# A change to a kernel

A Trainium2 kernel in raw Bass. Each change is traced through the code before it is run; then its result is given, and at the end why.

## The inputs

From the reference program:

~~~python
kernel_name = 'mk_xattn_ffn_d1_seqx_r4_c53b2c'
~~~

The reference program's inputs, by name, type and shape:

~~~text
x: float32 [4, 512, 512]
ctx_512: float32 [4, 512, 128]
L0_xattn_Wq: float32 [128, 128]
L0_xattn_Wk: float32 [128, 128]
L0_xattn_gamma_raw: float32 []
L0_ffn_w_gate: float32 [2048, 512]
L0_ffn_w_up: float32 [2048, 512]
L0_ffn_w_down: float32 [512, 2048]
~~~

## The kernel

This version passes the check below. Parts that the changes do not touch are left out, as marked.

~~~python
from contextlib import ExitStack
import concourse.bass as bass
from concourse import mybir
P = 128
F32 = mybir.dt.float32
F16 = mybir.dt.float16
I32 = mybir.dt.int32
I16 = mybir.dt.int16
I8 = mybir.dt.int8
U8 = mybir.dt.uint8
ALU = mybir.AluOpType
ACT = mybir.ActivationFunctionType
AX = mybir.AxisListType
BIG = 3.0e38
# ... lines 15 to 17 left out
def build(nc, x, ctx_h, Wq, Wk, gamma_raw, w_gate, w_up, w_down, out):
    B, N, D = x.shape
    DM = ctx_h.shape[2]
    F = w_gate.shape[0]
    NT = N // P
    KD = D // P
    KF = F // P
    HF = F // 2
    TILES = B * NT
    GROUP = 2048
    K_TOP = max(1, int(N * TOP_K_RATIO))
    SIM_SCALE = 1.0 / (float(DM // HEADS) ** 0.5 * HEADS)
# ... lines 30 to 32 left out
    ROUNDS = 4
# ... lines 34 to 36 left out
    assert NT == 4 and DM == P and F == 2048 and N == D == 512
    with ExitStack() as stack:
# ... lines 39 to 42 left out
        def sem(name):
            return stack.enter_context(nc.semaphore(name))
        X = sb("X", [P, B, NT, D])
        C = sb("C", [P, B, NT, DM])
        WgT = sb("WgT", [P, F // P, KD, P], F16)
        WuT = sb("WuT", [P, F // P, KD, P], F16)
        WdT = sb("WdT", [P, KF, D], F16)
# ... lines 50 to 71 left out
        junk_c = sb("junk_c", [P, NT, N], I8)
        junk_x = sb("junk_x", [P, 2, N], I8)
# ... lines 74 to 76 left out
        hT = sb("hT", [P, N])
        GT = sb("GT", [P, N])
        ROWS = [sb(f"rows{k}", [P, NT, N]) for k in range(2)]
        SIG = sb("sig", [P, NT, N])
        mask = sb("mask", [P, N])
        qx = sb("qx", [P, NT, D], F16)
# ... lines 83 to 85 left out
        bns = sb("bns", [P, NT, 6])
# ... lines 87 to 89 left out
        sd, nthr, thr_t, cs, c_fin, off, thr, ptmp = (srch[:, k, :] for k in range(8))
# ... lines 91 to 96 left out
        sumx, ssx, amx, var_x, rr, m_x, dx, amf, qsx = (xs[:, k, :] for k in range(9))
# ... lines 98 to 109 left out
        G = ps("G", [P, HF])
        U = ps("U", [P, HF])
        DN = ps("DN", [P, 512])
        AT = ps("AT", [P, 512])
        SIM = ps("SIM", [P, 512])
        TR = ps("TR", [P, 512])
        def at_bank(a, j):
            return (TR, AT, SIM, TR if a else DN)[j]
        place_t = place[:, :].unsqueeze(1).to_broadcast([P, NT, 8])
        def rounds_to(a):
            return ROUNDS * a + sum(k < a for k in ACT_LAST)
        def down_bank(i):
            return (DN, AT, SIM, TR)[i % NT] if i >= TILES - NT else DN
        def last_bank(c):
# ... lines 124 to 133 stand in the diff
        s_ctx2 = [sem(f"s_ctx2_{k}") for k in range(2)]
        s_xin = [sem(f"s_xin{k}") for k in range(B)]
        s_win = [[sem(f"s_win{w}_{g}") for g in range(4)] for w in range(3)]
        s_const = sem("s_const")
        s_wabs_act = sem("s_wabs_act")
# ... lines 139 to 153 left out
        sim_psum = sem("sim_psum")
        sim_ready = sem("sim_ready")
        tanh_ready = sem("tanh_ready")
# ... lines 157 to 160 left out
        simstat = sem("simstat")
        thr_act = sem("thr_act")
        thr_dve = sem("thr_dve")
        cnt_act = sem("cnt_act")
        miss_ready = sem("miss_ready")
        flag_psum = sem("flag_psum")
        a_ready = sem("a_ready")
        w_ready = sem("w_ready")
# ... lines 169 to 174 stand in the diff
        qx_ready = sem("qx_ready")
        xqT_ready = [sem(f"xqT_ready{k}") for k in range(NT)]
        g_psum = sem("g_psum")
        u_psum = sem("u_psum")
        u_first = sem("u_first")
        silu_done = sem("silu_done")
        mul_done = sem("mul_done")
# ... lines 182 to 201 left out
        def _(sp):
# ... lines 203 to 206 left out
            def w_load(w, src, g):
                if w < 2:
                    sp.dma_start(STAGE[w][:, g * GROUP:(g + 1) * GROUP].rearrange("p (c d) -> p c d", d=D),
# ... lines 210 to 214 left out
            def x_load(b):
                sp.dma_start(X[:, b], x[b].rearrange("(t p) d -> p t d", p=P)).then_inc(s_xin[b], 16)
# ... lines 217 to 247 left out
            def store(i):
                sp.wait_ge(final_done, i + 1)
                b, t = divmod(i, NT)
                sp.dma_start(out[b, t * P:(t + 1) * P, :], X[:, b, t, :]).then_inc(s_out, 16)
            def store_last(c):
                sp.wait_ge(final_half, c + 1)
                f = slice(c * D // 2, (c + 1) * D // 2)
                sp.dma_start(out[B - 1, N - P:N, f], X[:, B - 1, NT - 1, f]).then_inc(s_out, 16)
# ... lines 256 to 269 left out
        def _(pe):
# ... lines 271 to 273 left out
            def pre(a):
# ... lines 275 to 278 left out
                if a >= 2:
                    pe.wait_ge(x1_ready, NT * (a - 1))
# ... lines 281 to 285 left out
                    pe.wait_ge(s_msb, 1)
                pe.wait_ge(hT_ready, a + 1)
                nc.tensor.matmul(AT[:, :], M[:, :], hT[:, :], start=True, stop=True).then_inc(gt_psum, 1)
            def sims(a, *js):
                for j in js:
# ... lines 291 to 299 stand in the diff
                                     start=True, stop=True).then_inc(sim_psum, 1)
            def a_self(j):
# ... lines 302 to 311 stand in the diff
            def a_transposed(j):
                pe.wait_ge(a_ready, NT)
                for s in range(NT):
                    last = nc.tensor.matmul(at_bank(0, j)[:, s * P:(s + 1) * P], SIG[:, s, j * P:(j + 1) * P],
                                            identf[:, :], start=False, stop=(s == NT - 1))
                last.then_inc(aT_psum, 1)
            def a_transposes(a, *js):
                pe.wait_ge(a_ready, NT * a + NT)
                for j in js:
                    if j == 1 and a + 1 < B:
                        pe.wait_ge(GT_ready, a + 2)
                    if j == 0:
                        pe.wait_ge(x1_ready, NT * a)
# ... lines 325 to 331 stand in the diff
                        last = nc.tensor.transpose(at_bank(a, j)[:, s * P:(s + 1) * P], SIG[:, s, j * P:(j + 1) * P],
                                                   identf[:, :])
                    last.then_inc(aT_psum, 1)
            def miss_total(a):
                pe.wait_ge(miss_ready, a + 1)
                pe.wait_ge(GT_ready, min(a + 2, B))
                if a:
                    pe.wait_ge(x1_ready, NT * a - 2)
# ... lines 340 to 346 stand in the diff
                i, hs = divmod(u, 2)
                b, t = divmod(i, NT)
                if hs == 0:
                    pe.wait_ge(xqT_ready[t], 16 * (b + 1))
# ... lines 351 to 357 stand in the diff
                        last = nc.tensor.matmul(G[:, c * 512:(c + 1) * 512], xqT[:, t, k, :],
                                                WgT[:, 4 * n:4 * n + 4, k, :], start=(k == 0), stop=(k == KD - 1))
                last.then_inc(g_psum, 1)
# ... lines 361 to 367 stand in the diff
                for c in range(2):
                    n = 2 * hs + c
                    for k in range(KD):
                        last = nc.tensor.matmul(U[:, c * 512:(c + 1) * 512], xqT[:, t, k, :],
                                                WuT[:, 4 * n:4 * n + 4, k, :], start=(k == 0), stop=(k == KD - 1))
# ... lines 373 to 375 left out
            def down(i, hs):
                if hs == 0:
                    pe.wait_ge(hqT_ready[i % 2], 16 * (i // 2 + 1))
                if hs == 0:
# ... lines 380 to 385 left out
                    else:
                        pe.wait_ge(x1_ready, NT * B)
# ... lines 388 to 392 left out
            def down_last(c):
                i = TILES - 1
                pe.wait_ge(silu_done, 2 * TILES) if c else pe.wait_ge(x1_ready, NT * B)
                for k in range(KF):
                    if c == 0 and k in (0, KF // 2):
                        pe.wait_ge(hqT_last[k // (KF // 2)], 16)
                    last = nc.tensor.matmul(last_bank(c), hqT[:, i % 2, k, :],
                                            WdT[:, k, c * D // 2:(c + 1) * D // 2],
                                            start=(k == 0), stop=(k == KF - 1))
                last.then_inc(down_half, 1)
            def w_total(w):
# ... lines 404 to 407 left out
                if w == 2:
                    pe.wait_ge(x1_ready, NT)
                nc.tensor.matmul(DN[:, 0:4], onesf[:, :], wsum[:, w, :], start=True, stop=True).then_inc(s_wtot, 1)
            pe.wait_ge(s_const, 1)
            for k in range(WARM):
                nc.tensor.matmul(G[:, 0:P], onesf[:, :], onesf[:, :], start=True, stop=True)
            pe.wait_ge(s_const, 5)
            pre(0); m_product(); pre_g(0); sims(0, 0); sims(0, 1); sims(0, 2); sims(0, 3); w_total(0); pre(1); pre_g(1)
            sims(1, 0); sims(1, 1); sims(1, 2); sims(1, 3); w_total(1); miss_total(0); a_self(0)
            a_self(1); a_self(2); a_self(3); a_transposed(0); a_transposed(1); a_transposed(2); a_transposed(3); pre(2); pre_g(2); sims(2, 0); warm(8, 0)
            warm(8, 1); gate(0); up(0); miss_total(1); sims(2, 1); gate(1); w_total(2); sims(2, 2); sims(2, 3)
            a_transposes(1, 0); up(1); a_transposes(1, 1); gate(2); a_transposes(1, 2); a_transposes(1, 3); up(2)
            gate(3); up(3); pre(3); gate(4); up(4); gate(5); up(5); down(0, 0); gate(6); up(6); down(0, 1)
            gate(7); up(7); pre_g(3); gate(8); sims(3, 0); miss_total(2); sims(3, 1); up(8); sims(3, 2); gate(9)
            down(1, 0); down(1, 1); sims(3, 3); up(9); gate(10); up(10); gate(11); up(11); a_transposes(2, 0)
# ... lines 423 to 432 left out
        def _(act):
            A = nc.scalar.activation
            def evac_hT(a):
                act.wait_ge(ctxT_psum, a + 1)
                if a:
                    act.wait_ge(sim_psum, NT * a)
                A(hT[:, :], AT[:, :], ACT.Copy).then_inc(hT_ready, 1)
            def evac_GT(a):
                act.wait_ge(gt_psum, a + 1)
                A(GT[:, :], AT[:, :], ACT.Copy).then_inc(GT_ready, 1)
            def sims(a, *js):
                for j in js:
                    act.wait_ge(sim_psum, NT * a + j + 1)
                    if a >= 2 and j == 0:
                        act.wait_ge(qx_ready, NT * (a - 1))
# ... lines 448 to 459 stand in the diff
                    act.wait_ge(cnt_act, NT * rounds_to(a))
# ... lines 461 to 467 stand in the diff
                    act.wait_ge(x1_ready, NT * a + j + 1)
                    A(ROWS[a % 2][:, j, :], X[:, a, j, :], ACT.Identity, bias=sumx[:, j:j + 1],
                      scale=-float(D)).then_inc(xc_ready, 1)
            def x_squares(a, *js):
                for j in js:
                    act.wait_ge(x1_ready, NT * a + j + 1)
                    if NT * a + j >= 2:
                        act.wait_ge(ssx_ready, NT * a + j - 1)
                    A(junk_x[:, j % 2, :], X[:, a, j, :], ACT.Square, bias=sumx[:, j:j + 1], scale=-float(D),
                      accum_out=ssx[:, j:j + 1]).then_inc(ssx_ready, 1)
            def silu(u):
                i, hs = divmod(u, 2)
                b, t = divmod(i, NT)
                if u % (2 * NT) == 0:
                    act.wait_ge(xcoef, b + 1)
                act.wait_ge(g_psum, u + 1)
                if u >= 2:
                    act.wait_ge(mul_done, u - 1)
                A(sg[:, u % 2, :], G[:, :], ACT.Silu, scale=gsc[:, b % 2, t:t + 1]).then_inc(silu_done, 1)
            def squares(i):
                act.wait_ge(mul_done, 2 * i + 2)
                if i:
                    act.wait_ge(ssh_ready, i)
                if i >= 4:
                    act.wait_ge(hcoef, i - 3)
                A(junk_h[:, :], h[:, i % 2, :], ACT.Square, accum_out=ssh[:, i % 4:i % 4 + 1]).then_inc(ssh_ready, 1)
            def w_abs(w, *groups):
                for g in groups:
                    act.wait_ge(s_win[w][g], 16)
                    if w:
                        act.wait_ge(s_wabs_act, n_act[w - 1])
                    if w == 2:
                        act.wait_ge(s_wt[0][g], 16)
                    A(junk_w[w][:, g, :], STAGE[w][:, g * GROUP:(g + 1) * GROUP], ACT.Abs,
                      accum_out=wsum[:, w, g:g + 1]).then_inc(s_wabs_act, 1)
            def w_round(w, *groups):
                for g in groups:
                    act.wait_ge(s_wscale, w + 1)
                    A(QUANT[w][:, g].bitcast(I16),
                      STAGE[w][:, g * GROUP:(g + 1) * GROUP].rearrange("p (s f) -> p s f", s=2),
                      ACT.Copy, scale=ws[:, w:w + 1]).then_inc(s_wi, 1)
            def gamma_tanh():
                act.wait_ge(s_gamin, 16)
                A(gam[:, 1:2], gam[:, 0:1], ACT.Tanh, scale=0.5).then_inc(s_gam, 1)
            def m_copy():
# ... lines 513 to 519 stand in the diff
            w_round(1, 0); w_round(1, 1); counts(1, 0, 0); counts(1, 0, 1); w_round(1, 2); counts(1, 1, 0)
            counts(1, 1, 1); w_round(1, 3); counts(1, 2, 0); counts(1, 2, 1); centre(0, 0); x_squares(0, 0)
            centre(0, 1); x_squares(0, 1); centre(0, 2); x_squares(0, 2); counts(1, 3, 0); evac_hT(2)
# ... lines 523 to 541 stand in the diff
        def _(dve):
# ... lines 543 to 550 stand in the diff
                last.then_inc(simstat, 1)
            def x_stats(a, *js):
                if js[0] == 0:
                    dve.wait_ge(s_xin[a], 16)
                    if a:
                        dve.wait_ge(ln_done, a)
                for j in js:
                    V.bn_stats(bnx[:, j, :], X[:, a, j, :])
                dve.drain()
                for j in js:
                    last = V.bn_aggr(mvx[:, j, :], bnx[:, j, :])
# ... lines 562 to 568 stand in the diff
                dve.drain()
            def rank(a, j):
                if a in ACT_LAST:
                    rank_signs(a, j)
# ... lines 573 to 582 stand in the diff
            def note_misses(a):
                if a in ACT_LAST:
                    V.tensor_scalar(off, cs, 0.5, N / 2 - AIM, ALU.mult, ALU.add)
                    V.scalar_tensor_tensor(c_fin, m8[:, :, 0], -1.0, nthr, ALU.mult, ALU.is_equal)
                    dve.drain()
                    V.tensor_tensor(miss[:, :], off, off, ALU.mult)
# ... lines 589 to 597 left out
            def threshold(a):
                V.tensor_tensor(pick[:, :, :], place_t, off.unsqueeze(2).to_broadcast([P, NT, 8]), ALU.is_equal)
                dve.drain()
                V.tensor_tensor(pick[:, :, :], pick[:, :, :], m8[:, :, :], ALU.mult)
                dve.drain()
                V.tensor_reduce(thr, pick[:, :, :], AX.X, ALU.add)
                dve.drain()
# ... lines 605 to 611 stand in the diff
                    dve.wait_ge(w_ready, NT * (a - 1) + j + 1) if a else dve.wait_ge(lnx_ready[j], 1)
                    dve.wait_ge(aT_psum, NT * a + j + 1)
                    V.scalar_tensor_tensor(X[:, a, j, :], at_bank(a, j)[:, :], 1.0, X[:, a, j, :], ALU.mult, ALU.add,
# ... lines 615 to 621 stand in the diff
                dve.drain()
                V.tensor_scalar(amf[:, c], amx[:, c], D * Q_EPS * (LN_EPS * RMS_EPS) ** 0.5, 1.0 / 127.0,
                                ALU.max, ALU.mult)
                dve.drain()
                V.reciprocal(qsx[:, c], amf[:, c]).then_inc(qsx_ready, len(js))
            def general_path(a):
                dve.wait_ge(flag_psum, a + 1)
                V.tensor_reduce(flag[0:1, 0:1], AT[0:1, 0:NT], AX.X, ALU.add)
# ... lines 630 to 640 stand in the diff
                    V.tensor_tensor(hi, dl, hi, ALU.add)
                    dve.drain()
                    with dve.Fori(0, BISECTIONS):
                        V.tensor_scalar(dl, lo, 0.5, None, ALU.mult)
                        dve.drain()
# ... lines 646 to 652 stand in the diff
                        V.tensor_scalar(dr, c, float(K_TOP), None, ALU.is_lt)
                        dve.drain()
                        V.copy_predicated(lo, up.bitcast(I32), mid)
# ... lines 656 to 665 stand in the diff
                    V.tensor_scalar(off, c_fin, float(K_TOP - 8), float(K_TOP - 1), ALU.max, ALU.min)
                    dve.drain()
                    V.tensor_scalar(off, off, AIM, None, ALU.subtract)
                    dve.drain()
                    V.tensor_tensor(pick[:, :, :], place_t, off.unsqueeze(2).to_broadcast([P, NT, 8]), ALU.is_equal)
# ... lines 671 to 673 left out
                    V.tensor_reduce(thr, pick[:, :, :], AX.X, ALU.add)
                    dve.drain()
            def mul(u):
                i, hs = divmod(u, 2)
                dve.wait_ge(silu_done, u + 1)
# ... lines 679 to 682 left out
                V.tensor_tensor(h[:, i % 2, hs * HF:(hs + 1) * HF], U[:, :], sg[:, u % 2, :],
                                ALU.mult).then_inc(mul_done, 1)
            def h_absmax(i):
                dve.wait_ge(mul_done, 2 * i + 2)
                V.tensor_reduce(amh[:, i % 4:i % 4 + 1], h[:, i % 2, :], AX.X, ALU.max, apply_absolute_value=True)
            def last_mul(c):
                i, u = TILES - 1, 2 * TILES - 1
                if c == 0:
                    dve.wait_ge(silu_done, u + 1)
# ... lines 692 to 694 left out
                m = V.tensor_tensor(h[:, i % 2, HF + c * 512:HF + (c + 1) * 512], U[:, c * 512:(c + 1) * 512],
                                    sg[:, u % 2, c * 512:(c + 1) * 512], ALU.mult)
                if c == 1:
                    m.then_inc(mul_done, 1)
            def last_absmax(q):
                i = TILES - 1
                f = (slice(0, HF), slice(HF, HF + 512), slice(HF + 512, F))[q]
                dve.drain()
                V.tensor_reduce(aml[:, q:q + 1], h[:, i % 2, f], AX.X, ALU.max, apply_absolute_value=True)
            def last_floor():
                V.tensor_copy(aml[:, 3:4], hfl[:, (B - 1) % 2, NT - 1:NT])
            def last_scale():
                i, c = TILES - 1, slice((TILES - 1) % 4, (TILES - 1) % 4 + 1)
                dve.wait_ge(hcoef, i - 3)
                dve.drain()
                V.tensor_reduce(amh[:, c], aml[:, :], AX.X, ALU.max)
# ... lines 711 to 714 left out
            def last_round(hs):
                i, f = TILES - 1, slice(hs * HF, (hs + 1) * HF)
# ... lines 717 to 724 left out
            def h_scale(i):
                b, t = divmod(i, NT)
                c = slice(i % 4, i % 4 + 1)
# ... lines 728 to 734 left out
            def final(i):
# ... lines 736 to 738 left out
                V.scalar_tensor_tensor(X[:, b, t, :], down_bank(i)[:, :], dh[:, i % 4:i % 4 + 1], X[:, b, t, :],
                                       ALU.mult, ALU.add).then_inc(final_done, 1)
            def final_last(c):
                i, f = TILES - 1, slice(c * D // 2, (c + 1) * D // 2)
# ... lines 743 to 745 left out
                V.scalar_tensor_tensor(X[:, B - 1, NT - 1, f], last_bank(c), dh[:, i % 4:i % 4 + 1],
                                       X[:, B - 1, NT - 1, f], ALU.mult, ALU.add).then_inc(final_half, 1)
            def w_scale(w):
                dve.wait_ge(s_wtot, w + 1)
                V.tensor_reduce(wm[:, w:w + 1], DN[:, 0:4], AX.X, ALU.add)
                dve.drain()
                V.tensor_scalar(wm[:, w:w + 1], wm[:, w:w + 1], 1.0 / (F * D), Q_EPS, ALU.mult, ALU.max)
                dve.drain()
                V.reciprocal(ws[:, w:w + 1], wm[:, w:w + 1]).then_inc(s_wscale, 1)
            def w_abs(w, *groups):
                for g in groups:
                    dve.wait_ge(s_win[w][g], 16)
                    V.tensor_reduce(wsum[:, w, g:g + 1], STAGE[w][:, g * GROUP:(g + 1) * GROUP], AX.X, ALU.add,
                                    apply_absolute_value=True).then_inc(s_wabs_dve, 1)
# ... lines 760 to 773 left out
            w_abs(0, 0); sim_stats(0, 0, 1); sim_stats(0, 2, 3); w_abs(0, 2); w_abs(0, 3); w_scale(0); w_quant(0, 0)
# ... lines 775 to 801 left out
        def _(pool):
            G_ = nc.gpsimd
# ... lines 804 to 806 left out
            G_.memset(onesf[:, :], 1.0).then_inc(s_const, 1)
            G_.memset(identf[:, :], 0.0)
            for k, v in enumerate((-0.5, 0.5)):
                G_.memset(halfc[:, k:k + 1], v)
            for k in range(8):
                G_.memset(place[:, k:k + 1], 3.5 - k)
            pool.drain()
            G_.affine_select(out=identf[:, :], in_=identf[:, :], compare_op=ALU.not_equal, fill=1.0,
                             base=0, pattern=[[-1, P]], channel_multiplier=1).then_inc(s_const, 4)
            def gamma_coef():
                pool.wait_ge(s_gam, 1)
                G_.tensor_scalar(gam[:, 2:3], gam[:, 1:2], 0.125, 0.125, ALU.mult, ALU.add)
                G_.tensor_scalar(gam[:, 3:4], gam[:, 1:2], -0.5, 0.5, ALU.mult, ALU.add)
                G_.tensor_scalar(gam[:, 4:5], gam[:, 1:2], 0.5, -0.5, ALU.mult, ALU.add)
                pool.drain()
            def sigmoids(a, *js):
                for j in js:
                    pool.wait_ge(tanh_ready, NT * a + j + 1)
                    G_.tensor_scalar(SIG[:, j, :], SIG[:, j, :], gam[:, 2:3], gam[:, 2:3],
                                     ALU.mult, ALU.add).then_inc(sig_ready, 1)
            def first_threshold(a, p):
                js = slice(2 * p, 2 * p + 2)
                pool.wait_ge(simstat, 2 * a + p + 1)
                if a - 1 in ACT_LAST:
                    pool.wait_ge(miss_ready, a)
                G_.tensor_tensor(sd[:, js], mvs[:, js, 1], bc(root, 2), ALU.pow)
                pool.drain()
                G_.tensor_scalar(ptmp[:, js], sd[:, js], -START_Z, 0.0, ALU.mult, ALU.add)
                pool.drain()
                G_.tensor_tensor(nthr[:, js], ptmp[:, js], mvs[:, js, 0], ALU.subtract).then_inc(thr_act, 1)
            def update(a, r, p):
                js = slice(2 * p, 2 * p + 2)
                pool.wait_ge(cnt_act, NT * (rounds_to(a) + r) + 2 * p + 2)
                g = STEPS[r] / 2
                G_.tensor_scalar(ptmp[:, js], cs[:, js], N - 2 * AIM, g, ALU.add, ALU.mult)
                pool.drain()
                G_.tensor_tensor(ptmp[:, js], ptmp[:, js], sd[:, js], ALU.mult)
                pool.drain()
                last = G_.tensor_tensor(nthr[:, js], nthr[:, js], ptmp[:, js], ALU.subtract)
                if r < ROUNDS - 1 or a in ACT_LAST:
                    last.then_inc(thr_act, 1)
                else:
                    pool.drain()
                    G_.tensor_scalar(thr_t[:, js], nthr[:, js], -1.0, 0.0, ALU.mult, ALU.add).then_inc(thr_dve, 1)
            def ln_coef(a):
                pool.wait_ge(xstat, 2 * a + 2)
                G_.tensor_scalar(lnc[:, 3, :], mvx[:, :, 1], LN_EPS, 1.0, ALU.add, ALU.mult)
                pool.drain()
                G_.tensor_tensor(lnc[:, 0, :], lnc[:, 3, :], bc(rsq, NT), ALU.pow)
                pool.drain()
                G_.tensor_scalar(lnc[:, 1, :], lnc[:, 0, :], gam[:, 3:4], 1.0, ALU.mult, ALU.add)
                G_.tensor_scalar(lnc[:, 3, :], lnc[:, 0, :], gam[:, 4:5], 0.0, ALU.mult, ALU.add)
                pool.drain()
                G_.tensor_tensor(lnc[:, 2, :], lnc[:, 3, :], mvx[:, :, 0], ALU.mult).then_inc(ln_done, 1)
                pool.drain()
            def lnx(a, *js):
                for j in js:
                    m = G_.tensor_scalar(X[:, a, j, :], X[:, a, j, :], lnc[:, 1, j:j + 1], lnc[:, 2, j:j + 1],
                                         ALU.mult, ALU.add)
                    if a == 0:
                        m.then_inc(lnx_ready[j], 1)
            def add_a(a, *js):
                pool.drain()
# ... lines 870 to 875 stand in the diff
                pool.drain()
                G_.tensor_tensor(rr, var_x, bc(rsq, NT), ALU.pow)
                pool.drain()
                pool.wait_ge(qsx_ready, NT * a + NT)
                G_.tensor_tensor(m_x, rr, amx, ALU.mult)
                pool.drain()
                G_.tensor_scalar(dx, m_x, D * Q_EPS, 1.0 / (127.0 * D), ALU.max, ALU.mult)
                pool.drain()
                pool.wait_ge(s_wscale, 2)
                G_.tensor_scalar(gsc[:, a % 2, :], dx, wm[:, 0:1], 1.0 / UNIT, ALU.mult, ALU.mult)
                G_.tensor_scalar(usc[:, a % 2, :], dx, wm[:, 1:2], 1.0 / UNIT, ALU.mult, ALU.mult)
                pool.drain()
                G_.tensor_scalar(hfl[:, a % 2, :], usc[:, a % 2, :], 1.0 / (Q_EPS * RMS_EPS ** 0.5), 1.0,
                                 ALU.mult, ALU.mult)
                G_.tensor_tensor(su2[:, a % 2, :], usc[:, a % 2, :], usc[:, a % 2, :], ALU.mult).then_inc(xcoef, 1)
            def x_round(a, *js):
                for j in js:
                    pool.wait_ge(qsx_ready, NT * a + j + 1)
                    if a:
                        pool.wait_ge(xqT_ready[j], 16 * a)
                    G_.tensor_scalar(qx[:, j, :], ROWS[a % 2][:, j, :], qsx[:, j:j + 1], -UNIT,
                                     ALU.mult, ALU.mult).then_inc(qx_ready, 1)
            def d_coef(b):
                pool.wait_ge(xcoef, b + 1)
                pool.wait_ge(s_wscale, 3)
                G_.tensor_scalar(sud[:, b % 2, :], usc[:, b % 2, :], wm[:, 2:3], float(F) ** 0.5 / UNIT, ALU.mult, ALU.mult)
                pool.drain()
            def h_coef(i, n):
                b, t = divmod(i, NT)
                c, ts = slice(i % 4, i % 4 + n), slice(t, t + n)
                v, r, m = (hsc[:, 2 * k:2 * k + n] for k in range(3))
                pool.wait_ge(ssh_ready, i + n)
                G_.tensor_tensor(v, ssh[:, c], su2[:, b % 2, ts], ALU.mult)
                pool.drain()
                G_.tensor_scalar(v, v, F * RMS_EPS, 1.0, ALU.add, ALU.mult)
                pool.wait_ge(qh_ready, i + n)
                G_.tensor_tensor(m, amc[:, c], sud[:, b % 2, ts], ALU.mult)
                pool.drain()
                G_.tensor_tensor(r, v, bc(rsq, n), ALU.pow)
                pool.drain()
                if i + n > 4:
                    pool.wait_ge(final_done, i + n - 4)
                G_.tensor_tensor(dh[:, c], r, m, ALU.mult).then_inc(hcoef, n)
            def h_round(i):
                pool.wait_ge(qh_ready, i + 1)
                if i >= 2:
                    pool.wait_ge(hqT_ready[i % 2], 16 * (i // 2))
                G_.tensor_scalar(hq[:, i % 2, :], h[:, i % 2, :], qh[:, i % 4:i % 4 + 1], UNIT,
                                 ALU.mult, ALU.mult).then_inc(hq_ready, 1)
            gamma_coef(); first_threshold(0, 0); first_threshold(0, 1); update(0, 0, 0); update(0, 0, 1); update(0, 1, 0)
            update(0, 1, 1); update(0, 2, 0); update(0, 2, 1); update(0, 3, 0); update(0, 3, 1); ln_coef(0)
            lnx(0, 0); lnx(0, 1); lnx(0, 2); lnx(0, 3); sigmoids(0, 0); sigmoids(0, 1); sigmoids(0, 2)
            sigmoids(0, 3); first_threshold(1, 0); first_threshold(1, 1); update(1, 0, 0); update(1, 0, 1)
            update(1, 1, 0); update(1, 1, 1); update(1, 2, 0)
            update(1, 2, 1); ln_coef(1); update(1, 3, 0); x_round(0, 0); update(1, 3, 1); lnx(1, 0); lnx(1, 1)
            lnx(1, 2); x_round(0, 1); x_round(0, 2); x_round(0, 3); x_coef(0); lnx(1, 3); sigmoids(1, 0)
# ... lines 932 to 947 stand in the diff
        "L0_ffn_w_down"]
def kernel(**inputs):
    import numpy as _np
    import concourse.bacc as _bacc
    from concourse import mybir as _mybir
# ... lines 953 to 966 left out
~~~

## The check

Each version is built for the chip and then run in the instruction-level simulator with its race detector on. The run must end, and the outputs must be finite and agree with the reference within bounds. A version can fail by a data race, a semaphore race, a deadlock, NaN or inf, wrong values, a read of memory that it has not written, or a refusal by the build. The simulator fills memory that was never written with NaN and refuses most reads of bytes that still belong to an earlier tile. The race detector takes semaphore waits and drains, with what follows from them, as order. Queue order serves between TensorE's matmuls and transposes, except in the row-tile case below; on another engine it does not order a compute instruction's write after an earlier compute instruction's read, whatever the distance. It also counts as data races, when nothing orders them, two engines on one PSUM bank and 32-partition quadrant, reads included; two matmuls from different row tiles of one tiling mode into one bank and quadrant; and two Pool instructions in which different Q7 cores both read or both write the same 16 partitions, the cores being counted from each operand's start partition. A wait on an engine's compute instruction covers its earlier compute instructions. Most reads of SBUF or PSUM bytes last written under another tensor's name are refused, padding included.

## Change 1, to the kernel above

~~~diff
--- before.py
+++ after.py
@@ -124,10 +124,12 @@
             return (TR[:, 0:D // 2], G[:, 0:D // 2])[c]
         def sim_bank(a, j):
             if a == 0:
-                return (SIM[:, :], TR[:, :], U[:, 0:512], U[:, 512:1024])[j]
+                return (G[:, 0:512], G[:, 512:1024], U[:, 0:512], U[:, 512:1024])[j]
             if a == 1:
-                return (G[:, 0:512], G[:, 512:1024], U[:, 0:512], U[:, 512:1024])[j]
+                return (SIM[:, :], TR[:, :])[j % 2]
             return SIM[:, :]
+        def scores(a, j):
+            return ROWS[a % 2][:, j, :] if a else sim_bank(0, j)
         s_small = sem("s_small")
         s_gamin = sem("s_gamin")
         s_ctx = sem("s_ctx")
@@ -169,6 +171,7 @@
         aT_psum = sem("aT_psum")
         x1_ready = sem("x1_ready")
         xc_ready = sem("xc_ready")
+        xc_pool = sem("xc_pool")
         ssx_ready = sem("ssx_ready")
         qsx_ready = sem("qsx_ready")
         xcoef = sem("xcoef")
@@ -291,9 +294,9 @@
                     if j == 0:
                         pe.wait_ge(GT_ready, a + 1)
                     if a == 1 and j >= 2:
-                        pe.wait_ge(sim_ready, j + 1)
+                        pe.wait_ge(sim_ready, j - 1)
                     if a >= 2:
-                        pe.wait_ge(sim_ready, NT * a + j)
+                        pe.wait_ge(sim_ready, NT * (a - 1) + j)
                     if a >= 2 and j == 0:
                         pe.wait_ge(x1_ready, NT * (a - 1) - 1)
                     nc.tensor.matmul(sim_bank(a, j), GT[:, j * P:(j + 1) * P], hT[:, :],
@@ -302,10 +305,8 @@
                 pe.wait_ge(a_ready, j + 1)
                 if j == 1:
                     pe.wait_ge(GT_ready, 2)
-                if j == 0:
-                    pe.wait_ge(sim_ready, 2)
-                if j == 2:
-                    pe.wait_ge(sim_ready, 1)
+                if j in (0, 2):
+                    pe.wait_ge(sim_ready, NT)
                 if j == 3:
                     pe.wait_ge(s_wscale, 2)
                 nc.tensor.matmul(at_bank(0, j)[:, :], identf[:, :], SIG[:, j, :], start=True, stop=False)
@@ -325,7 +326,7 @@
                     if j == 1:
                         pe.wait_ge(x1_ready, NT * a - 2)
                     if j == 2:
-                        pe.wait_ge(sim_ready, NT * min(a + 2, B))
+                        pe.wait_ge(sim_ready, NT * (min(a + 2, B) - 1))
                     if j == 3:
                         pe.wait_ge(x1_ready, NT * a + 1)
                     for s in range(NT):
@@ -340,7 +341,7 @@
                 nc.tensor.matmul(AT[:, 0:NT], onesf[:, :], miss[:, :], start=True, stop=True).then_inc(flag_psum, 1)
             def warm(n, w):
                 pe.wait_ge(qx_ready, 1) if w else pe.wait_ge(xc_ready, 1)
-                pe.wait_ge(sim_ready, 2 * NT)
+                pe.wait_ge(a_ready, NT)
                 for k in range(n):
                     nc.tensor.matmul(U[:, 0:P], onesf[:, :], onesf[:, :], start=True, stop=True)
             def gate(u):
@@ -351,7 +352,7 @@
                 if i == 0:
                     pe.wait_ge(s_wt[0][2 * hs], 16)
                     pe.wait_ge(s_wt[0][2 * hs + 1], 16)
-                pe.wait_ge(silu_done, u) if u else pe.wait_ge(sim_ready, NT + 2)
+                pe.wait_ge(silu_done, u) if u else pe.wait_ge(a_ready, NT)
                 for c in range(2):
                     n = 2 * hs + c
                     for k in range(KD):
@@ -361,7 +362,7 @@
             def up(u):
                 i, hs = divmod(u, 2)
                 t = i % NT
-                pe.wait_ge(mul_done, u) if u else pe.wait_ge(sim_ready, 2 * NT)
+                pe.wait_ge(mul_done, u) if u else pe.wait_ge(a_ready, NT)
                 if i == 0:
                     pe.wait_ge(s_wt[1][2 * hs], 32)
                     pe.wait_ge(s_wt[1][2 * hs + 1], 32)
@@ -448,12 +449,12 @@
                     A(ROWS[a % 2][:, j, :], sim_bank(a, j), ACT.Copy).then_inc(sim_ready, 1)
             def tanhs(a, *js):
                 for j in js:
-                    act.wait_ge(sim_ready, NT * a + j + 1)
+                    act.wait_ge(sim_ready, NT * (a - 1) + j + 1) if a else act.wait_ge(sim_psum, j + 1)
                     if a and j == 0:
                         act.wait_ge(aT_psum, NT * a)
                         if a > 1:
                             act.wait_ge(w_ready, NT * (a - 1))
-                    A(SIG[:, j, :], ROWS[a % 2][:, j, :], ACT.Tanh, scale=0.5).then_inc(tanh_ready, 1)
+                    A(SIG[:, j, :], scores(a, j), ACT.Tanh, scale=0.5).then_inc(tanh_ready, 1)
             def counts(a, r, p):
                 act.wait_ge(thr_act, 2 * (rounds_to(a) + r) + p + 1)
                 if a and r == 0:
@@ -461,7 +462,7 @@
                     if a - 1 in ACT_LAST:
                         act.wait_ge(miss_ready, a)
                 for j in (2 * p, 2 * p + 1):
-                    A(junk_c[:, j, :].bitcast(U8) if r == ROUNDS else junk_c[:, j, :], ROWS[a % 2][:, j, :], ACT.Sign, bias=nthr[:, j:j + 1],
+                    A(junk_c[:, j, :].bitcast(U8) if r == ROUNDS else junk_c[:, j, :], scores(a, j), ACT.Sign, bias=nthr[:, j:j + 1],
                       accum_out=cs[:, j:j + 1]).then_inc(cnt_act, 1)
             def centre(a, *js):
                 for j in js:
@@ -513,7 +514,7 @@
                 act.wait_ge(s_m, 1)
                 A(M[:, :], DN[:, 0:DM], ACT.Copy, scale=SIM_SCALE).then_inc(s_msb, 1)
             act.preload_act_table(ACT.Silu)
-            evac_hT(0); m_copy(); evac_GT(0); gamma_tanh(); sims(0, 0); sims(0, 1); sims(0, 2); sims(0, 3); w_abs(0, 1); counts(0, 0, 0)
+            evac_hT(0); m_copy(); evac_GT(0); gamma_tanh(); w_abs(0, 1); counts(0, 0, 0)
             counts(0, 0, 1); counts(0, 1, 0); counts(0, 1, 1); evac_hT(1); counts(0, 2, 0); counts(0, 2, 1)
             counts(0, 3, 0); counts(0, 3, 1); evac_GT(1); w_abs(1, 0); w_abs(1, 1); w_abs(1, 2); w_abs(1, 3)
             sims(1, 0); sims(1, 1); sims(1, 2); tanhs(0, 0); sims(1, 3); tanhs(0, 1); tanhs(0, 2); tanhs(0, 3)
@@ -523,19 +524,19 @@
             centre(0, 3); x_squares(0, 3); counts(1, 3, 1); evac_GT(2); counts(1, 4, 0); counts(1, 4, 1)
             tanhs(1, 0); w_abs(2, 3); w_abs(2, 0); tanhs(1, 1); sims(2, 0); w_abs(2, 1); tanhs(1, 2); silu(0)
             w_abs(2, 2); sims(2, 1); tanhs(1, 3); silu(1); sims(2, 2); w_round(2, 0); w_round(2, 1); sims(2, 3)
-            w_round(2, 2); w_round(2, 3); centre(1, 0); silu(2); squares(0); counts(2, 0, 0); counts(2, 0, 1)
-            silu(3); centre(1, 1); counts(2, 1, 0); counts(2, 1, 1); silu(4); counts(2, 2, 0); x_squares(1, 0)
-            counts(2, 2, 1); x_squares(1, 1); centre(1, 2); centre(1, 3); silu(5); counts(2, 3, 0); squares(1)
+            w_round(2, 2); w_round(2, 3); silu(2); squares(0); counts(2, 0, 0); counts(2, 0, 1)
+            silu(3); counts(2, 1, 0); counts(2, 1, 1); silu(4); counts(2, 2, 0); x_squares(1, 0)
+            counts(2, 2, 1); x_squares(1, 1); silu(5); counts(2, 3, 0); squares(1)
             silu(6); counts(2, 3, 1); counts(2, 4, 0); evac_hT(3); counts(2, 4, 1); silu(7); x_squares(1, 2)
             x_squares(1, 3); evac_GT(3); sims(3, 0); sims(3, 1); silu(8); tanhs(2, 0); tanhs(2, 1); tanhs(2, 2)
             squares(2); sims(3, 2); squares(3); silu(9); tanhs(2, 3); sims(3, 3); counts(3, 0, 0); silu(10)
-            silu(11); squares(4); squares(5); centre(2, 0); counts(3, 0, 1); counts(3, 1, 0); silu(12)
-            centre(2, 1); counts(3, 1, 1); counts(3, 2, 0); silu(13); x_squares(2, 0); x_squares(2, 1)
-            centre(2, 2); counts(3, 2, 1); counts(3, 3, 0); counts(3, 3, 1); centre(2, 3); x_squares(2, 2)
+            silu(11); squares(4); squares(5); counts(3, 0, 1); counts(3, 1, 0); silu(12)
+            counts(3, 1, 1); counts(3, 2, 0); silu(13); x_squares(2, 0); x_squares(2, 1)
+            counts(3, 2, 1); counts(3, 3, 0); counts(3, 3, 1); x_squares(2, 2)
             silu(14); counts(3, 4, 0); counts(3, 4, 1); silu(15); x_squares(2, 3); squares(6); squares(7)
             silu(16); silu(17); tanhs(3, 0); silu(18); silu(19); squares(8); tanhs(3, 1); tanhs(3, 2); tanhs(3, 3)
-            silu(20); silu(21); squares(9); centre(3, 0); centre(3, 1); x_squares(3, 0); x_squares(3, 1)
-            centre(3, 2); centre(3, 3); x_squares(3, 2); x_squares(3, 3); silu(22); silu(23); squares(10)
+            silu(20); silu(21); squares(9); x_squares(3, 0); x_squares(3, 1)
+            x_squares(3, 2); x_squares(3, 3); silu(22); silu(23); squares(10)
             silu(24); silu(25); squares(11); silu(26); silu(27); silu(28); squares(12); squares(13); silu(29)
             silu(30); silu(31); squares(14); squares(15)
         @block.vector
@@ -543,8 +544,8 @@
             V = nc.vector
             def sim_stats(a, *js):
                 for j in js:
-                    dve.wait_ge(sim_ready, NT * a + j + 1)
-                    V.bn_stats(bns[:, j, :], ROWS[a % 2][:, j, 0:N // 2])
+                    dve.wait_ge(sim_ready, NT * (a - 1) + j + 1) if a else dve.wait_ge(sim_psum, j + 1)
+                    V.bn_stats(bns[:, j, :], scores(a, j)[:, 0:N // 2])
                 dve.drain()
                 for j in js:
                     last = V.bn_aggr(mvs[:, j, :], bns[:, j, :])
@@ -562,7 +563,7 @@
                 last.then_inc(xstat, 1)
             def rank_signs(a, j):
                 dve.wait_ge(cnt_act, NT * (rounds_to(a) + ROUNDS) + j + 1)
-                V.scalar_tensor_tensor(mask[:, :], junk_c[:, j, :].bitcast(U8), -BIG, ROWS[a % 2][:, j, :],
+                V.scalar_tensor_tensor(mask[:, :], junk_c[:, j, :].bitcast(U8), -BIG, scores(a, j),
                                        ALU.mult, ALU.add)
                 dve.drain()
                 V.max(m8[:, j, :], mask[:, :])
@@ -573,10 +574,10 @@
                     return
                 if j % 2 == 0:
                     dve.wait_ge(thr_dve, 2 * a + j // 2 + 1)
-                V.tensor_scalar(mask[:, :], ROWS[a % 2][:, j, :], thr_t[:, j:j + 1], None, ALU.is_ge, ALU.add,
+                V.tensor_scalar(mask[:, :], scores(a, j), thr_t[:, j:j + 1], None, ALU.is_ge, ALU.add,
                                 accum_out=c_fin[:, j:j + 1])
                 dve.drain()
-                V.scalar_tensor_tensor(mask[:, :], mask[:, :], -BIG, ROWS[a % 2][:, j, :], ALU.mult, ALU.add)
+                V.scalar_tensor_tensor(mask[:, :], mask[:, :], -BIG, scores(a, j), ALU.mult, ALU.add)
                 dve.drain()
                 V.max(m8[:, j, :], mask[:, :])
                 dve.drain()
@@ -605,7 +606,7 @@
             def masked(a, *js):
                 for j in js:
                     dve.wait_ge(sig_ready, NT * a + j + 1)
-                    V.scalar_tensor_tensor(SIG[:, j, :], ROWS[a % 2][:, j, :], thr[:, j:j + 1], SIG[:, j, :],
+                    V.scalar_tensor_tensor(SIG[:, j, :], scores(a, j), thr[:, j:j + 1], SIG[:, j, :],
                                            ALU.is_ge, ALU.mult).then_inc(a_ready, 1)
             def x1(a, *js):
                 for j in js:
@@ -615,7 +616,7 @@
                                            accum_out=sumx[:, j:j + 1]).then_inc(x1_ready, 1)
             def x_absmax(a, *js):
                 for j in js:
-                    dve.wait_ge(xc_ready, NT * a + j + 1)
+                    dve.wait_ge(xc_pool, NT * (a - 1) + j + 1) if a else dve.wait_ge(xc_ready, j + 1)
                     V.tensor_reduce(amx[:, j:j + 1], ROWS[a % 2][:, j, :], AX.X, ALU.max, apply_absolute_value=True)
             def x_scale(a, *js):
                 c = slice(js[0], js[-1] + 1)
@@ -630,11 +631,13 @@
                 dve.drain()
                 missed = dve.value_load(flag[0:1, 0:1].bitcast(I32))
                 lo, hi, mid, c, up, dl, dr = (brk[:, k, :] for k in range(7))
-                rows = ROWS[a % 2]
+                parts = [(slice(0, NT), ROWS[a % 2][:, :, :])] if a else [
+                    (slice(2 * k, 2 * k + 2), t_[:, :].rearrange("p (j n) -> p j n", n=N)) for k, t_ in enumerate((G, U))]
                 with dve.If(missed != 0):
-                    V.tensor_reduce(lo, rows[:, :, :], AX.X, ALU.min)
-                    V.tensor_reduce(hi, rows[:, :, :], AX.X, ALU.max)
-                    V.tensor_reduce(dl, rows[:, :, :], AX.X, ALU.max, apply_absolute_value=True)
+                    for js, rows in parts:
+                        V.tensor_reduce(lo[:, js], rows, AX.X, ALU.min)
+                        V.tensor_reduce(hi[:, js], rows, AX.X, ALU.max)
+                        V.tensor_reduce(dl[:, js], rows, AX.X, ALU.max, apply_absolute_value=True)
                     dve.drain()
                     V.tensor_scalar(dl, dl, 1e-6, 1e-37, ALU.mult, ALU.add)
                     dve.drain()
@@ -646,7 +649,7 @@
                         V.scalar_tensor_tensor(mid, hi, 0.5, dl, ALU.mult, ALU.add)
                         dve.drain()
                         for j in range(NT):
-                            V.tensor_scalar(mask[:, :], rows[:, j, :], mid[:, j:j + 1], None, ALU.is_ge, ALU.add,
+                            V.tensor_scalar(mask[:, :], scores(a, j), mid[:, j:j + 1], None, ALU.is_ge, ALU.add,
                                             accum_out=c[:, j:j + 1])
                             dve.drain()
                         V.tensor_scalar(up, c, float(K_TOP), None, ALU.is_ge)
@@ -656,10 +659,10 @@
                         V.copy_predicated(hi, dr.bitcast(I32), mid)
                         dve.drain()
                     for j in range(NT):
-                        V.tensor_scalar(mask[:, :], rows[:, j, :], hi[:, j:j + 1], None, ALU.is_ge, ALU.add,
+                        V.tensor_scalar(mask[:, :], scores(a, j), hi[:, j:j + 1], None, ALU.is_ge, ALU.add,
                                         accum_out=c_fin[:, j:j + 1])
                         dve.drain()
-                        V.scalar_tensor_tensor(mask[:, :], mask[:, :], -BIG, rows[:, j, :], ALU.mult, ALU.add)
+                        V.scalar_tensor_tensor(mask[:, :], mask[:, :], -BIG, scores(a, j), ALU.mult, ALU.add)
                         dve.drain()
                         V.max(m8[:, j, :], mask[:, :])
                         dve.drain()
@@ -870,6 +873,11 @@
                 for j in js:
                     pool.wait_ge(a_ready, NT * a + j + 1)
                     G_.tensor_tensor(X[:, a, j, :], X[:, a, j, :], SIG[:, j, :], ALU.add).then_inc(w_ready, 1)
+            def centre(a, *js):
+                for j in js:
+                    pool.wait_ge(x1_ready, NT * a + j + 1)
+                    G_.tensor_scalar(ROWS[a % 2][:, j, :], X[:, a, j, :], -float(D), sumx[:, j:j + 1],
+                                     ALU.mult, ALU.add).then_inc(xc_pool, 1)
             def x_coef(a):
                 pool.wait_ge(ssx_ready, NT * a + NT)
                 G_.tensor_scalar(var_x, ssx, (1.0 + RMS_EPS) / float(D) ** 3, LN_EPS * RMS_EPS, ALU.mult, ALU.add)
@@ -932,16 +940,16 @@
             sigmoids(1, 1); sigmoids(1, 2); sigmoids(1, 3); add_a(1, 0); add_a(1, 1); first_threshold(2, 0)
             add_a(1, 2); first_threshold(2, 1); add_a(1, 3); h_round(0); update(2, 0, 0); update(2, 0, 1)
             update(2, 1, 0); update(2, 1, 1); h_round(1); update(2, 2, 0); update(2, 2, 1); ln_coef(2)
-            update(2, 3, 0); x_round(1, 0); x_round(1, 1); x_round(1, 2); x_round(1, 3); update(2, 3, 1)
+            update(2, 3, 0); centre(1, 0); centre(1, 1); centre(1, 2); centre(1, 3); x_round(1, 0); x_round(1, 1); x_round(1, 2); x_round(1, 3); update(2, 3, 1)
             d_coef(0); h_coef(0, 2); lnx(2, 0); x_coef(1); h_round(2); lnx(2, 1); lnx(2, 2); lnx(2, 3)
             sigmoids(2, 0); sigmoids(2, 1); h_round(3); first_threshold(3, 0); sigmoids(2, 2); sigmoids(2, 3)
             first_threshold(3, 1); h_coef(2, 2); add_a(2, 0); add_a(2, 1); add_a(2, 2); d_coef(1); update(3, 0, 0)
             h_round(4); update(3, 0, 1); update(3, 1, 0); add_a(2, 3); h_round(5); update(3, 1, 1)
             update(3, 2, 0); h_coef(4, 2); update(3, 2, 1); ln_coef(3); update(3, 3, 0); update(3, 3, 1)
-            lnx(3, 0); x_round(2, 0); x_round(2, 1); x_round(2, 2); x_round(2, 3); x_coef(2); h_round(6)
+            lnx(3, 0); centre(2, 0); centre(2, 1); centre(2, 2); centre(2, 3); x_round(2, 0); x_round(2, 1); x_round(2, 2); x_round(2, 3); x_coef(2); h_round(6)
             h_coef(6, 2); h_round(7); lnx(3, 1); lnx(3, 2); lnx(3, 3); sigmoids(3, 0); sigmoids(3, 1)
             sigmoids(3, 2); sigmoids(3, 3); d_coef(2); h_round(8); add_a(3, 0); add_a(3, 1); add_a(3, 2)
-            add_a(3, 3); h_coef(8, 2); h_round(9); x_round(3, 0); x_round(3, 1); x_round(3, 2); x_round(3, 3)
+            add_a(3, 3); h_coef(8, 2); h_round(9); centre(3, 0); centre(3, 1); centre(3, 2); centre(3, 3); x_round(3, 0); x_round(3, 1); x_round(3, 2); x_round(3, 3)
             x_coef(3); h_round(10); h_round(11); h_round(12); h_coef(10, 2); h_round(13); h_round(14); d_coef(3)
             h_coef(12, 2); h_coef(14, 1); h_coef(15, 1)
 _INS = ["x", "ctx_512", "L0_xattn_Wq", "L0_xattn_Wk", "L0_xattn_gamma_raw", "L0_ffn_w_gate", "L0_ffn_w_up",
~~~

### Trace

1. The diff, hunk by hunk.
- `sim_bank`: attention 0 moves to the four banks of G and U; attention 1 alternates SIM and TR. New `scores(a, j)` is a PSUM bank for a=0 and ROWS otherwise.
- New semaphore `xc_pool`.
- PE `sims`, `a_self`, `a_transposes`: `sim_ready` waits are renumbered, because attention 0 no longer increments it and attention 1 now uses SIM and TR. `warm`, `gate(0)` and `up(0)` wait on `a_ready` instead.
- ACT `tanhs` and `counts` read `scores`; for a=0 `tanhs` waits on `sim_psum`.
- ACT queue: `sims(0, ·)` removed, `centre(1..3)` removed.
- DVE `sim_stats`, `rank_signs`, `rank`, `masked` and `general_path` read `scores`; `x_absmax` waits on `xc_pool` for a≥1.
- Pool: new `centre`, queued before `x_round` for a=1, 2, 3.

2. Counting `sim_ready`. The first increment is now `sims(1, 0)`, value 1. PE `sims(1, 2)` reuses SIM and needs `sims(1, 0)` evacuated: `sim_ready >= j - 1 = 1`. For j=3 it needs 2, for TR. `sims(2, 0)` waits 4*(1)+0 = 4, so all of attention 1 is out; `sims(3, 3)` waits 4*2+3 = 11, which is `sims(3, 2)`. `a_self(0)` and `a_self(2)` write TR and SIM after `sim_ready >= 4`. `a_transposes(1, 2)` waits 4*(3-1) = 8, and a=2, a=3 wait 12, the total over three attentions. The renumbering is consistent.

3. Reuse of G and U by the FFN. `gate(0)` waits `a_ready >= 4`. `masked(0, 3)` is the last DVE read of U and increments `a_ready`; it follows `sig_ready`, which follows Pool's sigmoid, which follows `tanh_ready`. So ACT's reads and DVE's reads are both behind that wait. `up(0)` and `warm` take the same wait. This closes. PE's warm-up writes to G precede `sims(0, 0)` on TensorE, where queue order serves.

4. Operand rules. `rank` passes mask (SBUF) and scores (PSUM); `masked` passes scores (PSUM) and SIG (SBUF). The Trainium skill (PSUM) allows at most one tensor input from PSUM on VectorE, and both have one. Pool's `centre` touches ROWS, X and sumx only, all SBUF. `general_path` reduces G and U as [P, 2, 512], each one PSUM input into `lo[:, js]`. Legal.

5. Now PSUM sharing between ACT and DVE for a=0. The banks are j=0: G low, j=1: G high, j=2: U low, j=3: U high. The Trainium skill (PSUM) says that two different engines on one bank and quadrant collide, ScalarE-read with VectorE-read included. So every DVE read of bank j needs an order against every ACT read of bank j, which ROWS in SBUF did not need.
 - `sim_stats(0, 0, 1)` against `counts(0, 0, 0)`: `simstat` reaches 1, Pool's `first_threshold(0, 0)` increments `thr_act`, and `counts` waits `thr_act >= 1`. For p=1, values 2 and 2. Ordered.
 - `counts(0, 3, p)` against `rank(0, j)`: Pool's `update(0, 3, p)` waits `cnt_act` 12+2p+2 (14, then 16), then increments `thr_dve`; `rank` waits `thr_dve >= j // 2 + 1`. Ordered. That a=0 takes this branch shows in the queue: `counts(1, 4, ·)` exists and no `counts(0, 4, ·)` does.
 - `tanhs(0, j)` against `masked(0, j)`: ordered by `sig_ready`, as in step 3.

6. The remaining pair: is `tanhs(0, j)` ordered with `rank(0, j)`? The ACT side is:
 `act.wait_ge(NT * (a - 1) ...) if a else act.wait_ge(sim_psum, j + 1)`. For a=0, j=0 that is `sim_psum >= 1`, met long before. The DVE side reads the bank twice: `V.tensor_scalar(mask[:, :], scores(a, j), thr_t...)` and `V.scalar_tensor_tensor(mask[:, :], mask[:, :], -BIG, scores(a, j), ...)`. Its wait is `thr_dve` alone.

 Does an earlier ACT wait bring rank(0, 0) in? Between `counts(0, 3, 1)` and `tanhs(0, 0)` ACT runs `evac_GT(1)`, `w_abs(1, 0..3)`, `sims(1, 0)`, `sims(1, 1)`, `sims(1, 2)`. `evac_GT(1)` waits `gt_psum >= 2`; PE's matmul for it needs `hT_ready >= 2`, from `evac_hT(1)`, before `counts(0, 2, 0)`. `w_abs(1, ·)` waits on loads and on `s_wabs_act`. `sims(1, 0..2)` wait `sim_psum` 5, 6, 7, and PE's `sims(1, 2)` waits `sim_ready >= 1`. PE's `w_total(0)` comes earlier in its queue and concerns weight sums. `miss_total(0)`, whose `miss_ready` wait would follow rank, is queued after `sims(1, 3)`. No printed wait carries rank(0) to ACT.

7. The other direction: does `rank(0, j)` follow `tanhs(0, j)`? `thr_dve` comes from Pool's `update(0, 3, p)`, which stands before `sigmoids(0, 0)` in Pool's queue and has waited only on `counts`. So no tanh is behind it. A preceding DVE wait could do it only if an item such as `sim_stats(1, 2, 3)` stood before all of rank(0); that wait, `sim_ready >= 4`, would cover `tanhs(0, 0)` but not `tanhs(0, 1)` to `tanhs(0, 3)`, which follow `sims(1, 3)` on ACT. The tail of DVE's queue (lines 775 to 801) is left out. A DVE wait on something after `tanhs(0, 3)` before rank(0) would have to come from `sig_ready`, or from later ACT work. `w_scale(1)` waits `s_wtot >= 2`; PE's `w_total(1)` needs `sims(1, 3)`, whose matmul needs only `sim_ready >= 2`, before any tanh. So the pair is unordered on the printed lines, for j=1, 2, 3 especially.

8. Pool `centre`. It reads X and sumx after `x1_ready >= 4a + j + 1`, and writes ROWS[a % 2], last read by `masked(a, j)` on DVE, which precedes `x1`; ACT's counts and tanh come before `masked` through `cnt_act` and `sig_ready`. `x_absmax(1, 0)` waits `xc_pool >= 1`, and (3, 3) waits 12. sumx is rewritten by `x1(a + 1)` on DVE, after DVE waited on `xc_pool`. `x_round` waits `qsx_ready`, behind `x_absmax`, so Pool's own read after write is covered. No data race here.

9. Can moving `centre` deadlock? `centre(1, 0)` now sits behind `update(2, 3, 0)`, which needs `counts(2, 3, 0)`, which follows `silu(5)` on ACT, which needs `mul_done >= 4`, hence DVE's `mul(3)`. If DVE's queue holds `x_absmax(1, ·)` before `mul(3)`, that is a cycle. DVE's order is in the lines left out, so this stays open.

10. Weighing. Ordering of the FFN reuse, the semaphore counts and the Pool centring close. What does not close is ACT's `tanhs(0, j)` against DVE's `rank(0, j)` in one PSUM bank, with no wait in either direction. It comes in attention 0, before the possible cycle of step 9. The forecast is a data race in PSUM, with a deadlock as the lesser alternative.

Verdict before the run: it fails with a data race (chance of passing: 15 in 100).

### Result

The version failed with a data race.

~~~text
PsumBankConflict: PSUM bank conflict (core 0): Activation READ(G) and the earlier DVE READ(G) both use PSUM bank 0, partitions 0-31, and nothing orders them: the earlier instruction is DVE instruction #28 and engine Activation is only synchronized with DVE instructions through #11.
Prior Instruction I-1894 : DVE TensorScalarPtr out=[dt.float32@mask_set:[[512, 128], [1, 512]]] in=[dt.float32@mask_set:[[512, 128], [1, 512]], -300000000000000000000000000000000000000, dt.float32@G_set:[[1024, 128], [1, 512]]] op0=AluOpType.mult reverse0=False op1=AluOpType.add reverse1=False apply_transpose=False is_tensor_scalar_addr=False is_scalar_tensor_tensor=True is_tensor_tensor_scan=False negate_second_output=False 
Current Instruction I-1436 : ACT Activation wait:S[sim_psum]>=1 out=[dt.float32@sig_set:[[2048, 128], [1, 512]]] in=[dt.float32@G_set:[[1024, 128], [1, 512]], 0, 0.5, 0] func=ActivationFunctionType.Tanh  update:S[tanh_ready]++1
~~~

## Trying a fix

Steps 6 and 7 found it: ACT I-1436 is `tanhs(0, 0)`, DVE I-1894 (#28) the second read in `rank(0, 0)`. ACT's known DVE prefix, #11, ends before #28, so `rank` can await `tanh_ready` without a cycle; that also orders `general_path(0)`.

~~~diff
--- before.py
+++ after.py
@@ -575,4 +575,6 @@
                 if j % 2 == 0:
                     dve.wait_ge(thr_dve, 2 * a + j // 2 + 1)
+                if a == 0:
+                    dve.wait_ge(tanh_ready, j + 1)
                 V.tensor_scalar(mask[:, :], scores(a, j), thr_t[:, j:j + 1], None, ALU.is_ge, ALU.add,
                                 accum_out=c_fin[:, j:j + 1])
~~~

Each `rank(0, j)` now follows ACT's last read of its bank, and later DVE reads follow too. `tanhs(0, 1)` to `tanhs(0, 3)` add only `sims(1, 3)`, which needs `sim_ready >= 2`, so the new wait closes no cycle. The order of values is unchanged. The main risk is step 9: `centre(1, 0)` behind `update(2, 3, 0)` may deadlock against the unprinted DVE queue. Chance of passing: 72 in 100.

The patched version deadlocked.

~~~text
DeadlockException: Deadlock detected!
simulate(): machine quiescent with 43 timeline(s) still parked — deadlock:
  core 0 I-121: parked on SemWait { wait: SyncWait { sync_type: semaphore, id: 186, ant_name: Some("hq_ready"), wait_mode: sem_ge_imm, wait_value: Some(2), wait_reg: None }, receive_overhead_ns: 0 }
  core 0 I-1595: parked on SemWait { wait: SyncWait { sync_type: semaphore, id: 179, ant_name: Some("g_psum"), wait_mode: sem_ge_imm, wait_value: Some(6), wait_reg: None }, receive_overhead_ns: 4 }
  core 0 I-2277: parked on SemWait { wait: SyncWait { sync_type: semaphore, id: 170, ant_name: Some("xc_pool"), wait_mode: sem_ge_imm, wait_value: Some(1), wait_reg: None }, receive_overhead_ns: 7 }
  core 0 I-2279: parked on DeviceAcquire { device: Engine { engine: DVE, component: WAIT_STAGE }, role: OTHER, parts: DeviceParts { mask: 65535, mode: 0 } }
[cut]
~~~

### A second try, on top of the first

The PSUM race is gone; the deadlock it hid now shows. I-2277 is `x_absmax(1, 0)` awaiting `xc_pool >= 1`. ACT's I-1595, at `g_psum >= 6`, is `silu(5)`; its finished `counts(2, 2, 1)` needed Pool's `update(2, 1, 1)`. The wait for `hq_ready >= 2` shows `h_round(1)` undone, so Pool likely stands there on `qh_ready >= 2`, whose DVE producer likely follows `x_absmax(1, 0)`. The moved `centre(1, 0)` is behind it: a cycle. Finished `silu(4)` needed `gate(4)`, after `pre(3)`'s `x1_ready >= 8`, so all four centrings can precede `h_round(1)`. That point supplies `xc_pool` without waiting for `h_scale(1)`. Attention 2 repeats the shape at `h_round(5)`; its centrings move after `add_a(2, 3)`. The message is cut.

~~~diff
--- before.py
+++ after.py
@@ -942,12 +942,12 @@
             sigmoids(1, 1); sigmoids(1, 2); sigmoids(1, 3); add_a(1, 0); add_a(1, 1); first_threshold(2, 0)
             add_a(1, 2); first_threshold(2, 1); add_a(1, 3); h_round(0); update(2, 0, 0); update(2, 0, 1)
-            update(2, 1, 0); update(2, 1, 1); h_round(1); update(2, 2, 0); update(2, 2, 1); ln_coef(2)
-            update(2, 3, 0); centre(1, 0); centre(1, 1); centre(1, 2); centre(1, 3); x_round(1, 0); x_round(1, 1); x_round(1, 2); x_round(1, 3); update(2, 3, 1)
+            update(2, 1, 0); update(2, 1, 1); centre(1, 0); centre(1, 1); centre(1, 2); centre(1, 3); h_round(1); update(2, 2, 0); update(2, 2, 1); ln_coef(2)
+            update(2, 3, 0); x_round(1, 0); x_round(1, 1); x_round(1, 2); x_round(1, 3); update(2, 3, 1)
             d_coef(0); h_coef(0, 2); lnx(2, 0); x_coef(1); h_round(2); lnx(2, 1); lnx(2, 2); lnx(2, 3)
             sigmoids(2, 0); sigmoids(2, 1); h_round(3); first_threshold(3, 0); sigmoids(2, 2); sigmoids(2, 3)
             first_threshold(3, 1); h_coef(2, 2); add_a(2, 0); add_a(2, 1); add_a(2, 2); d_coef(1); update(3, 0, 0)
-            h_round(4); update(3, 0, 1); update(3, 1, 0); add_a(2, 3); h_round(5); update(3, 1, 1)
+            h_round(4); update(3, 0, 1); update(3, 1, 0); add_a(2, 3); centre(2, 0); centre(2, 1); centre(2, 2); centre(2, 3); h_round(5); update(3, 1, 1)
             update(3, 2, 0); h_coef(4, 2); update(3, 2, 1); ln_coef(3); update(3, 3, 0); update(3, 3, 1)
-            lnx(3, 0); centre(2, 0); centre(2, 1); centre(2, 2); centre(2, 3); x_round(2, 0); x_round(2, 1); x_round(2, 2); x_round(2, 3); x_coef(2); h_round(6)
+            lnx(3, 0); x_round(2, 0); x_round(2, 1); x_round(2, 2); x_round(2, 3); x_coef(2); h_round(6)
             h_coef(6, 2); h_round(7); lnx(3, 1); lnx(3, 2); lnx(3, 3); sigmoids(3, 0); sigmoids(3, 1)
             sigmoids(3, 2); sigmoids(3, 3); d_coef(2); h_round(8); add_a(3, 0); add_a(3, 1); add_a(3, 2)
~~~

`centre(1, 0)` to `centre(1, 3)` wait only for `x1_ready` up to 8, which the stalled run had reached, so `x_absmax(1, 0)` can proceed. Counts stay at four per attention, and `x_round` still waits `qsx_ready`. The risk lies in attention 2, where `x1(2, 3)` must not depend on `h_round(5)`, and in attention 3, whose centrings stay behind `h_coef(8, 2)` and `h_round(9)`; the DVE queue that decides both is unprinted. Chance of passing: 71 in 100.

The patched version passed the check.

The run confirms the cure of both faults in the simulator; the patched version was not run on a chip. The guess at the left-out DVE queue behind `h_round(1)` fits it. It adds more order than shown needed: moving attention 2's centrings makes `h_round(5)` and `update(3, 1, 1)` wait for `x1(2, 3)`, and no run tested that move alone. That attention 2 repeats the shape was not shown: in the kernel before the change ACT ran `squares(5)`, which needs `mul(11)`, before `centre(2, 0)`, so `x_absmax(2, 0)` cannot stand ahead of `mul(11)` in DVE's queue. The left-out place of the producer of `qh_ready` could still close a cycle there. The patch gives up `tanhs(0, j)` overlapping `rank(0, j)`.

## Why change 1 failed

Race: the message and the Trainium skill's PSUM page give the rule. The page measured ScalarE-read against VectorE-read on one bank and quadrant as an error with mostly wrong data. In the earlier passing kernel `sims(0, ·)` copied the scores to ROWS in SBUF, where two readers needed no order. On a chip the reads would be liable to that error and to wrong data whenever they overlap in time; how often that happens here was not run.

Deadlock: each engine takes its queue in order, so an instruction moved to another queue inherits every wait in front of it there. None of those waits may depend on what the moved instruction releases. In the earlier kernel ACT ran `centre(1, 0)` before `silu(2)`, ahead of everything that needs `mul(3)`. On Pool it stood behind `h_round(1)`, which waits `qh_ready >= 2`; that count likely comes from `h_scale(1)`, whose lines are left out, and through it needs `mul(3)`. The second message shows `mul(3)` undone: `silu(5)` waits for `gate(5)`, which stands behind `up(4)` and its wait `mul_done >= 4`, while DVE is parked at `x_absmax(1, 0)`.

The trace in hindsight. The forecast was right about the race. Steps 6 and 7 decided it. Step 6 is too narrow in calling this the remaining pair: `general_path(0)` reads the same banks inside its `If`, and on the printed lines its `flag_psum` wait brings in no tanh either.

Step 7 leaned on a DVE queue whose tail is left out, and the first message settles its doubt for j=0: nothing there ordered the two. Its stress on j=1, 2, 3 was not tested by that run. Step 8's claim that DVE waits on `xc_pool` before `x1(a + 1)` also rests on left-out order.

Step 9's lesser alternative was real too, hidden until the race was gone. It named the right hinge, `mul(3)`, but looked only at `update(2, 3, 0)`, directly in front of `centre(1, 0)`. Pool likely stopped earlier, at `h_round(1)`, so moving the centrings only to just before `update(2, 3, 0)` would have left them behind it.

To carry over. When a change lets readers use a PSUM bank directly in place of an SBUF copy, list every pair of reads from different engines on that bank and quadrant and find a wait, or a chain of waits, for each, because on trn2 two reads there also collide. When it moves work to another engine's queue, check every wait ahead of the new place, not only the nearest one.
